# A change to a kernel

A Trainium2 kernel in raw Bass. Each change is traced through the code before it is run; then its result is given, and at the end why.

## The inputs

From the reference program:

~~~python
kernel_name = 'mk_xattn_ffn_d4_seqx_r4_a17d77'
~~~

The reference program's inputs, by name, type and shape:

~~~text
x: float32 [8, 256, 256]
ctx_1024: float32 [8, 77, 256]
fside_SxS2_0: float32 [256, 77]
L0_xattn_Wq: float32 [16, 256, 16]
L0_xattn_bq: float32 [16, 16]
L0_xattn_Wk: float32 [16, 256, 16]
L0_xattn_bk: float32 [16, 16]
L0_xattn_Wv: float32 [16, 256, 16]
L0_xattn_bv: float32 [16, 16]
L0_xattn_Wo: float32 [256, 256]
L0_xattn_bo: float32 [256]
L0_ffn_w1: float32 [1024, 256]
L0_ffn_conv_w: float32 [1024, 1, 3]
L0_ffn_conv_b: float32 [1024]
L0_ffn_w2: float32 [256, 1024]
L1_xattn_Wq: float32 [256, 256]
L1_xattn_Wk: float32 [256, 256]
L1_xattn_Wv: float32 [256, 256]
L1_xattn_Wp: float32 [256, 256]
L1_xattn_bp: float32 [256]
L1_xattn_ln_g: float32 [16]
L1_xattn_ln_b: float32 [16]
L1_ffn_in_proj_w: float32 [768, 256]
L1_ffn_in_proj_b: float32 [768]
L1_ffn_out_w: float32 [256, 256]
L1_ffn_out_b: float32 [256]
L1_ffn_gate_w: float32 [8, 256]
L1_ffn_gate_b: float32 [8]
L1_ffn_w1: float32 [8, 1024, 256]
L1_ffn_b1: float32 [8, 1024]
L1_ffn_w2: float32 [8, 256, 1024]
L1_ffn_b2: float32 [8, 256]
L1_ffn_ln1_g: float32 [256]
L1_ffn_ln1_b: float32 [256]
L1_ffn_ln2_g: float32 [256]
L1_ffn_ln2_b: float32 [256]
L2_xattn_Wq: float32 [256, 256]
L2_xattn_Wkv: float32 [256, 512]
L2_xattn_Wo: float32 [256, 256]
L2_xattn_rel_bias: float32 [32, 16]
L2_ffn_signatures_raw: float32 [64, 256]
L2_ffn_knot_values: float32 [8]
L2_ffn_temperature: float32 [1]
L2_ffn_compress_w1: float32 [256, 64]
L2_ffn_compress_b1: float32 [64]
L2_ffn_compress_w2: float32 [64, 2]
L2_ffn_compress_b2: float32 [2]
L2_ffn_spline_w1: float32 [64, 2, 16]
L2_ffn_spline_b1: float32 [64, 16]
L2_ffn_spline_w2: float32 [64, 16, 1]
L2_ffn_spline_b2: float32 [64, 1]
L2_ffn_directions: float32 [64, 256]
L2_ffn_norm_gamma: float32 [256]
L2_ffn_norm_beta: float32 [256]
L2_ffn_output_scale: float32 [1]
L3_ffn_weight: float32 [256, 256]
~~~

## The kernel

This version passes the check below. Parts that the changes do not touch are left out, as marked.

~~~python
# ... lines 1 to 3 stand in the diff
from concourse import mybir
F32 = mybir.dt.float32
BF16 = mybir.dt.bfloat16
U32 = mybir.dt.uint32
ALU = mybir.AluOpType
ACT = mybir.ActivationFunctionType
AX = mybir.AxisListType
P = 128
B = 8
S = 256
T = S // P
NT = B * T
D = 256
C = D // P
S2 = 77
H = 16
DH = D // H
# ... lines 21 to 23 left out
FC = FF // P
E = 8
G = 128
NTILES = 64
NCL = 8
TPC = NTILES // NCL
GRID = 16
COMP = 64
KNOTS = 8
BUCKETS = 32
NREL = S + S2 - 1
TABLE = 3 * GRID + GRID + 1 + D
EPS = 1e-5
ROUND = 1.5 * 2.0 ** 23
NORMS = ("ffn0", "norm2", "spline", "ctx3", "ffn3")
STAGES = ("att0", "ffn0", "att1", "qkv", "samp", "moe", "norm2", "att2", "route", "gates", "tail")
def relative_bucket(rel):
    half = BUCKETS // 2
# ... lines 42 to 51 left out
PACK1 = dict(before=P, in_w=C * 3 * D, in_b=3 * D, out_w=C * D, out_b=D, gate_w=C * E, gate_b=E, eb1=E * FC, eb2=D,
             ln1g=D, ln1b=D, ln2g=D, ln2b=D, onehot=NREL, rel=H)
PACK2 = dict(wq2=C * D, wk2=C * D, wv2=C * D, wo2=C * D,
             sig=D, knots=KNOTS, temp=1, oscale=1, cw1=C * COMP, cb1=1, cw2=2, cb2=2, table=TABLE,
             ng=D, nb=D, had=C * D, w3=C * D)
# ... lines 57 to 62 left out
        self.eng, self.sem, self.base, self.reg, self.per, self.n = eng, sem, 0, None, 0, 0
    def begin(self, reg, per):
        self.reg, self.per, self.n = reg, per, 0
# ... lines 66 to 69 left out
    def inc(self, ins):
        ins.then_inc(self.sem, 1)
        self.n += 1
        if self.reg is None:
            self.base += 1
            self.n = 0
    def sync(self):
        value = self.base + self.n
        if self.reg is not None:
            value = self.reg * self.per + value
        self.eng.wait_ge(self.sem, value)
    def link(self, ins):
        self.inc(ins)
        self.sync()
def program(nc, pack0, pack1, pack2, x_in, ctx_in, ctxT_in, w1T_in, w2T_in, ew1_in, ew2_in, out):
    with ExitStack() as ctx:
        def sb(name, shape, dt=F32):
            return ctx.enter_context(nc.sbuf_tensor(name, shape, dt))
        def sem(name):
            return ctx.enter_context(nc.semaphore(name))
        def sems(stage, *names):
            return {"stage": stage, **{n: sem(f"{stage}_{n}") for n in names}}
        X = sb("X", [P, NT, D])
        CTX = sb("CTX", [S2, B, D])
        CTXT = sb("CTXT", [P, C, B, S2])
        W0 = sb("W0", [P, N0])
        W1 = sb("W1", [P, N1])
# ... lines 97 to 99 left out
        identb = sb("identb", [P, P], BF16)
        neghalf = sb("neghalf", [P, NT * H])
        PS = ctx.enter_context(nc.psum_tensor("PS", [P, 8, 512], F32))
        assert N2 + KEEP0 <= N0, (N2 + KEEP0, N0)
        w = {}
        for tensor, pack, at in ((W0, PACK0, 0), (W1, PACK1, 0), (W0, PACK2, KEEP0)):
# ... lines 106 to 108 left out
        ident, ones, blk, iota = w["ident"], w["ones"], w["blk"], w["iota"]
        def kc(name, n):
            return w[name].rearrange("p (c n) -> p c n", c=C)
        def bank(b, n=512, at=0, parts=P):
            return PS[0:parts, b, at:at + n]
        class Cut:
            def __init__(self, tensor, at=0, end=None):
                self.t, self.at, self.end = tensor, at, end
            def __call__(self, n, parts=P, dt=F32):
                words = n if dt != BF16 else n // 2
                v = self.t[0:parts, self.at:self.at + words]
                self.at += words
                assert self.end is None or self.at <= self.end, (self.at, self.end)
                assert self.at <= self.t.shape[1], self.at
                return v.bitcast(BF16) if dt == BF16 else v
        small = sb("small", [P, 1024])
        csmall = Cut(small)
        stats = csmall(T * 6).rearrange("p (t s) -> p t s", t=T)
# ... lines 127 to 139 left out
        var_ready, rstd_ready, z_ready = (sem(n) for n in ("var_ready", "rstd_ready", "z_ready"))
        def nth(s, i):
            return i + B * NORMS.index(s["stage"])
        def ln_dve(ch, v, i, s, z, src=None):
# ... lines 144 to 172 left out
        CHUNKS = [min(P * c, HS - P) for c in range(NCH)]
# ... lines 174 to 184 left out
        QROWS = 32
# ... lines 186 to 210 left out
        cut = Cut(big, C * FF + FC * D, F_END)
# ... lines 212 to 274 left out
        def att_dve(v, ch, lay):
            s = at_
            def stats_of(j):
                b = j % 2
                if j >= 2:
                    v.wait_ge(s["z_ready"], SAMPLE(lay, j) - 1)
                for t in range(T):
                    ch.inc(v.bn_stats(a_stats[b][:, t, :], X[:, T * j + t, :]))
                ch.sync()
                for t in range(T):
                    ch.inc(v.bn_aggr(a_mv[b][:, t, :], a_stats[b][:, t, :]))
                ch.sync()
                v.tensor_scalar(a_ve[b], a_mv[b][:, :, 1], EPS, None, ALU.add).then_inc(s["var_ready"], 1)
# ... lines 288 to 319 left out
            def normed(u):
                o3 = bank(6 + u % 2, H * (DH + 1)).rearrange("p (h d) -> p h d", h=H)
                v.wait_ge(s["o_full"], PTILE(lay, u) + 1)
                if u:
                    v.wait_ge(s["on_ready"], PTILE(lay, u))
                ch.link(v.reciprocal(a_rec, o3[:, :, DH]))
                v.tensor_tensor(a_O.rearrange("p (h d) -> p h d", h=H), o3[:, :, 0:DH],
                                a_rec.unsqueeze(2).broadcast_to([P, H, DH]), ALU.mult).then_inc(s["on_ready"], 1)
# ... lines 328 to 332 left out
            def centered():
                v.wait_ge(in_ffn, 48)
                for name, wsum in zip(("wk1", "wq1"), a_wsum):
                    w3 = w[name].rearrange("p (g d) -> p g d", d=DH)
# ... lines 337 to 356 left out
            def keys_kept():
                for n in range(4):
                    m, half = n // 2, n % 2
                    v.wait_ge(s["k_psum"], 4 * lay + n + 1)
                    for w2 in range(2):
                        dst = a_KB[lay][:, m, w2, 4 * half:4 * half + 4, :].rearrange("p b s -> p (b s)")
                        src = bank(n, 4 * S2)
# ... lines 364 to 392 left out
            for u in range(NT + 1):
                i, odd = divmod(u, 2)
                if u >= 1:
                    normed(u - 1)
                if lay == 1 and odd and i + 2 < B:
                    head_normed(i + 2)
                if lay == 1 and not odd and i + 2 < B:
                    query_vars(i + 2)
                if u + 2 < NT:
                    scores(u + 2)
                if u >= 1:
# ... lines 404 to 409 stand in the diff
                        z_of(j)
                    else:
                        stats_of(j)
        def key_vars(v, ch, n):
            s = at_
            v.wait_ge(s["ksq_ready"], n + 1)
            ch.link(v.tensor_reduce(a_kvar[:, n * 2 * H:(n + 1) * 2 * H],
                                    a_ksq[:, n * 2 * D:(n + 1) * 2 * D].rearrange("p (g d) -> p g d", d=DH), AX.X, ALU.add))
# ... lines 418 to 429 left out
        def att_pool(g, lay):
# ... lines 431 to 434 left out
            def biased(j):
                bias = w["bo0" if lay == 0 else "bp1"].unsqueeze(1).broadcast_to([P, T, D])
                g.wait_ge(s["z_ready"], SAMPLE(lay, j) + 1)
                xs = X[:, T * j:T * j + T, :]
                g.tensor_tensor(xs, xs, bias, ALU.add).then_inc(s["xb_ready"], 1)
            def rstd_of(j):
                g.wait_ge(s["var_ready"], SAMPLE(lay, j) + 1)
                g.tensor_tensor(a_rstd[j % 2], a_ve[j % 2], neghalf[:, 0:T], ALU.pow).then_inc(s["rstd_ready"], 1)
# ... lines 443 to 490 left out
        def att_act(a, lay):
            s = at_
            scale = {0: DH ** -0.5, 1: 1.0, 2: 1.0}[lay]
            def taken(*key):
                a.wait_ge(s["ring_full"], ring[(lay,) + key] + 1)
            def extra(kind, j):
# ... lines 497 to 500 left out
                elif kind == "kt":
                    for m in range(C):
                        for w2 in range(2):
                            ins = a.activation(a_KB[lay][:, m, w2, j, :], bank(b, S2, m * S2), ACT.Identity,
                                               bias=a_bpar[:, w2:w2 + 1], scale=a_gpar[:, w2:w2 + 1])
# ... lines 506 to 672 left out
            def turned(u):
                pe.wait_ge(s["on_ready"], PTILE(lay, u) + 1)
                for c in range(C):
                    ins = pe.transpose(bank(6 + u % 2, P, c * P), a_O[:, c * P:(c + 1) * P], ident)
                ins.then_inc(s["ot_full"], 1)
# ... lines 678 to 724 left out
        cut = Cut(big)
# ... lines 726 to 731 left out
        cut = Cut(scr)
# ... lines 733 to 755 left out
        ffn0 = sems("ffn0", "wsum_ready", "wsum_psum", "taps_ready", "w_ready", "wide1_ready", "zT_psum", "zT_ready", "h_psum", "g_ready", "y_psum", "silu_ready", "amax_ready", "amaxT_psum",
                    "wide2_ready", "row2_psum", "row2_ready", "scaled_ready", "aq_ready", "o_psum", "o_kept")
        def ternary(ch, v, src, dst, inv):
            ch.link(v.tensor_scalar(src, src, inv, ROUND, ALU.mult, ALU.add))
            ch.link(v.tensor_scalar(src, src, ROUND, 1.0, ALU.subtract, ALU.min))
            ch.link(v.tensor_scalar(dst, src, -1.0, None, ALU.max))
# ... lines 762 to 764 left out
            def stats_of(i):
                b = i % 2
                for t in range(T):
                    ch.inc(v.bn_stats(f_stats[b][:, t, :], X[:, T * i + t, :]))
                ch.sync()
                for t in range(T):
                    ch.inc(v.bn_aggr(f_mv[b][:, t, :], f_stats[b][:, t, :]))
                ch.sync()
                v.tensor_scalar(f_ve[b], f_mv[b][:, :, 1], EPS, None, ALU.add).then_inc(var_ready, 1)
# ... lines 774 to 785 left out
                v.tensor_copy(f_wide1, f_deq.unsqueeze(2).broadcast_to([P, T, P])).then_inc(s["wide1_ready"], 1)
# ... lines 787 to 802 left out
                v.tensor_tensor(f_amax, f_top[:, 0, :], f_top[:, 1, :], ALU.max).then_inc(s["amax_ready"], 1)
# ... lines 804 to 842 left out
            v.sem_inc(s["w_ready"], 1)
# ... lines 844 to 865 left out
            def rstd_of(i):
                g.wait_ge(var_ready, i + 1)
                g.tensor_tensor(f_rstd[i % 2], f_ve[i % 2], neghalf[:, 0:T], ALU.pow).then_inc(rstd_ready, 1)
# ... lines 869 to 899 left out
            def normed(i):
                a.wait_ge(s["zT_psum"], i + 1)
                if i:
                    a.wait_ge(s["g_ready"], PAIRS * i)
                a.activation(f_row1, bank(4, S, S), ACT.Copy)
                a.activation(f_zT, bank(4).bitcast(BF16)[:, 0:C * S].rearrange("p (c s) -> p c s", c=C),
                             ACT.Copy).then_inc(s["zT_ready"], 1)
# ... lines 907 to 1024 left out
        cut = Cut(big)
# ... lines 1026 to 1029 left out
        cut = Cut(scr, FF * C + FC * D)
# ... lines 1031 to 1035 left out
        two = lambda view: [view() for _ in range(2)]
        cut = Cut(scr)
# ... lines 1038 to 1060 left out
        SLOT = sb("SLOT", [P, NT * 2], U32)
        SHARE = sb("SHARE", [P, NT, 2])
# ... lines 1063 to 1076 left out
        cut = Cut(scr, 8192)
# ... lines 1078 to 1087 left out
        qkv = sems("qkv", "var_ready", "rstd_ready", "z_ready", "zT_psum", "zT_ready", "qkv_psum", "q_evac", "v_evac", "z_kept", "bias_psum", "bias_ready")
# ... lines 1089 to 1097 left out
        def tiles(i, t=0, n=1):
# ... lines 1099 to 1117 left out
            v.tensor_scalar(q_rstd, q_mv[:, :, 1], EPS, None, ALU.add).then_inc(s["var_ready"], 1)
# ... lines 1119 to 1141 left out
            g.tensor_tensor(q_rstd, q_rstd, neghalf[:, 0:NT], ALU.pow).then_inc(s["rstd_ready"], 1)
# ... lines 1143 to 1150 left out
            a.sem_inc(s["zT_ready"], 2)
# ... lines 1152 to 1172 left out
            pe.sem_inc(s["zT_psum"], 2)
# ... lines 1174 to 1275 left out
                v.tensor_scalar(s_ve[u % 2], s_mv[u % 2][:, 1:2], EPS, None, ALU.add).then_inc(s["var_ready"], 1)
# ... lines 1277 to 1280 left out
            def normed(u):
                v.wait_ge(s["rstd_ready"], u + 1)
                v.wait_ge(s["y_taken"], turns(TAKES, u + 1))
                v.scalar_tensor_tensor(out=m_X1[:, tile_of(u), :], in0=s_yg[u % 2], scalar=s_rstd[u % 2], in1=w["ln1b"],
                                       op0=ALU.mult, op1=ALU.add).then_inc(s["x1_ready"], 1)
# ... lines 1286 to 1406 left out
            def rstd_of(u):
                g.wait_ge(s["var_ready"], u + 1)
                g.tensor_tensor(s_rstd[u % 2], s_ve[u % 2], neghalf[:, 0:1], ALU.pow).then_inc(s["rstd_ready"], 1)
# ... lines 1410 to 1485 left out
            def turned(u):
                pe.wait_ge(s["x1_ready"], u + 1)
                if u:
                    pe.wait_ge(s["xT_ready"], u)
                for c in range(C):
                    ins = pe.transpose(bank(7, P, c * P), m_X1[:, tile_of(u), c * P:(c + 1) * P], ident)
                ins.then_inc(s["xT_psum"], 1)
# ... lines 1493 to 1725 left out
            def rstd_of(i):
                g.wait_ge(var_ready, nth(s, i) + 1)
                g.tensor_tensor(n_rstd[i % 2], n_ve[i % 2], neghalf[:, 0:T], ALU.pow).then_inc(rstd_ready, 1)
# ... lines 1729 to 1771 left out
        cut = Cut(big)
        r_Z = cut(NT * D).rearrange("p (n d) -> p n d", n=NT)
        g_v, g_low, g_val, g_dif = (cut(NT * NCL) for _ in range(4))
        g_in, g_at = (cut(NT * NCL * (KNOTS - 1)).rearrange("p (n k) -> p n k", k=KNOTS - 1) for _ in range(2))
        r_OH = cut(NT * NTILES).rearrange("p (n c l) -> p n c l", n=NT, c=NCL)
        r_pick = cut(NT * NTILES)
        r_comp = cut(NT * 2).rearrange("p (n j) -> p n j", n=NT)
# ... lines 1779 to 1781 left out
        cut = Cut(scr)
# ... lines 1783 to 1791 left out
        r_h = [cut(S, parts=COMP) for _ in range(2)]
# ... lines 1793 to 1797 left out
        def route_dve(v, ch):
# ... lines 1799 to 1811 left out
            def stats_of(i):
                for t in range(T):
                    ch.inc(v.bn_stats(r_stats[i % 2][:, t, :], X[:, T * i + t, :]))
                ch.sync()
                for t in range(T):
                    ch.inc(v.bn_aggr(r_mv[i % 2][:, t, :], r_stats[i % 2][:, t, :]))
                ch.sync()
                v.tensor_scalar(r_ve[i % 2], r_mv[i % 2][:, :, 1], EPS, None, ALU.add).then_inc(s["var_ready"], 1)
            stats_of(0)
            stats_of(1)
            for i in range(B):
                v.wait_ge(s["rstd_ready"], i + 1)
# ... lines 1824 to 1832 left out
            v.tensor_tensor(r_comp, bank(3, NT * 2).rearrange("p (n j) -> p n j", n=NT), cb2, ALU.add).then_inc(s["cp_ready"], 1)
        def route_pool(g):
            s = route
            for i in range(B):
                g.wait_ge(s["var_ready"], i + 1)
                g.tensor_tensor(r_rstd[i % 2], r_ve[i % 2], neghalf[:, 0:T], ALU.pow).then_inc(s["rstd_ready"], 1)
        def route_act(a):
            s = route
            for i in range(B):
                a.wait_ge(s["zT_psum"], i + 1)
                a.activation(r_zT[i % 2], bank(0).rearrange("p (c n) -> p c n", c=C), ACT.Copy).then_inc(s["zT_ready"], 1)
                a.wait_ge(s["h_psum"], i + 1)
                a.activation(r_h[i % 2], bank(1 + i % 2, S, 0, COMP), ACT.Gelu, bias=w["cb1"][0:COMP, :]).then_inc(s["h_ready"], 1)
            a.wait_ge(s["cp_ready"], 1)
            a.activation(r_comp, r_comp, ACT.Tanh)
        def route_pe(pe):
            s = route
            cw1 = kc("cw1", COMP)
            pe.wait_ge(s["sig_ready"], 1)
            for c in range(C):
                ins = pe.transpose(bank(0, NTILES, c * NTILES), r_q[:, c * P:(c + 1) * P], ident[0:NTILES, 0:NTILES])
            ins.then_inc(s["sig_psum"], 1)
            pe.wait_ge(s["sigT_ready"], 1)
# ... lines 1856 to 1862 stand in the diff
                if i:
                    pe.wait_ge(s["zT_ready"], i)
                for t in range(T):
                    for c in range(C):
                        ins = pe.transpose(bank(0, P, c * S + t * P), r_Z[:, T * i + t, c * P:(c + 1) * P], ident)
                ins.then_inc(s["zT_psum"], 1)
                if i:
                    compressed(i - 1)
                pe.wait_ge(s["zT_ready"], i + 1)
                for k in range(C):
                    ins = pe.matmul(bank(1 + i % 2, S, 0, COMP), cw1[:, k, :], r_zT[i % 2][:, k, :], start=(k == 0), stop=(k == C - 1))
                ins.then_inc(s["h_psum"], 1)
# ... lines 1875 to 1880 left out
        def gates_dve(v, ch):
# ... lines 1882 to 1888 left out
            def calibrated(scores, turn):
                args = g_v.rearrange("p (b t c) -> p b t c", b=4, t=4) if turn == 0 else g_v.rearrange("p (n c) -> p n c", n=NT)
                v.tensor_scalar(args, scores, r_temp, -87.0, ALU.mult, ALU.max).then_inc(s["arg_ready"], 1)
                v.wait_ge(s["exp_ready"], turn + 1)
# ... lines 1893 to 1923 left out
            ch.link(v.tensor_reduce(r_sel, pick.rearrange("p n c l -> p n l c"), AX.X, ALU.add))
            first_max(calibrated(r_sel, 1), r_ohl)
            ch.link(v.tensor_tensor(r_OH, r_ohc.unsqueeze(3).broadcast_to([P, NT, NCL, TPC]),
                                    r_ohl.unsqueeze(2).broadcast_to([P, NT, NCL, TPC]), ALU.mult))
        def gates_pool(g):
            pass
        def gates_act(a):
            s = gates
# ... lines 1932 to 1949 stand in the diff
        f3_z = cut(T * D).rearrange("p (t d) -> p t d", t=T)
        f3_zT = cut(C * S).rearrange("p (c s) -> p c s", c=C)
# ... lines 1952 to 2221 stand in the diff
                sp.dma_start(out[i, :, :].rearrange("(t p) d -> p t d", p=P),
                             X[:, T * i:T * i + T, :]).then_inc(out_stored, 16)
            sp.wait_ge(out_stored, 16 * B)
        block = ctx.enter_context(nc.Block())
        @block.sync
        def _(sp):
            sp.dma_start(CTXT[:, :, :, :], ctxT_in.rearrange("(c p) b s -> p c b s", p=P)).then_inc(in_ctx, 16)
# ... lines 2229 to 2234 left out
            sp.dma_start(W1[:, :], pack1).then_inc(in_w2, 16)
# ... lines 2236 to 2241 left out
            sp.dma_start(CTX[:, :, :], ctx_in.rearrange("b s d -> s b d")).then_inc(in_ctx, 16)
# ... lines 2243 to 2380 left out
        ident=np.eye(P, dtype=np.float32), ones=np.ones((P, P), np.float32),
# ... lines 2382 to 2392 left out
        before=np.triu(np.ones((P, P), np.float32), 1),
        in_w=_rows(a["L1_ffn_in_proj_w"].T), in_b=_row(a["L1_ffn_in_proj_b"]),
        out_w=_rows(a["L1_ffn_out_w"].T), out_b=_row(a["L1_ffn_out_b"]),
# ... lines 2396 to 2408 left out
        oscale=_all(a["L2_ffn_output_scale"]), cw1=_rows(a["L2_ffn_compress_w1"]),
        cb1=_pad(a["L2_ffn_compress_b1"][:, None]), cw2=_pad(a["L2_ffn_compress_w2"]), cb2=_all(a["L2_ffn_compress_b2"]),
        table=np.concatenate([spline, spline], 0), ng=_all(a["L2_ffn_norm_gamma"]), nb=_all(a["L2_ffn_norm_beta"]),
# ... lines 2412 to 2420 left out
    for name, array in arrays.items():
        sent[name] = np.ascontiguousarray(array)
        args.append(nc.dram_tensor(name, array.shape, F32, kind="ExternalInput").ap())
# ... lines 2424 to 2427 left out
~~~

## The check

Each version is built for the chip and then run in the instruction-level simulator with its race detector on. The run must end, and the outputs must be finite and agree with the reference within bounds. A version can fail by a data race, a semaphore race, a deadlock, NaN or inf, wrong values, a read of memory that it has not written, or a refusal by the build. The simulator fills memory that was never written with NaN and refuses most reads of bytes that still belong to an earlier tile.

## Change 1, to the kernel above

~~~diff
--- before.py
+++ after.py
@@ -1,3 +1,4 @@
+import itertools
 from contextlib import ExitStack
 import numpy as np
 import concourse.bass as bass
@@ -404,6 +405,8 @@
                     residual(u - 1)
                 if lay == 0 and u == 5:
                     centered()
+                if lay == 2 and u in (12, 13):
+                    last_weights_dve(v, ch, u - 12)
                 j = i + AHEAD[lay] + 1
                 if j < B:
                     if odd:
@@ -1856,7 +1859,7 @@
             def compressed(i):
                 pe.wait_ge(s["h_ready"], i + 1)
                 for t in range(T):
-                    ins = pe.matmul(bank(3, 2, 2 * (T * i + t)), r_h[i % 2][:, t * P:(t + 1) * P], w["cw2"][0:COMP, :], start=True, stop=True)
+                    ins = pe.matmul(bank(3, 2, 2 * (t * B + i)), r_h[i % 2][:, t * P:(t + 1) * P], w["cw2"][0:COMP, :], start=True, stop=True)
                 return ins
             for i in range(B):
                 pe.wait_ge(s["z_kept"], i + 1)
@@ -1932,18 +1935,19 @@
             for turn in range(2):
                 a.wait_ge(s["arg_ready"], turn + 1)
                 a.activation(g_v, g_v, ACT.Exp, scale=-1.0).then_inc(s["exp_ready"], 1)
+                if turn == 0:
+                    last_weights_act(a)
         def gates_pe(pe):
-            pass
+            last_weights_pe(pe)
         cut = Cut(scr)
-        b_hh, b_h2 = (cut(T * GRID).rearrange("p (t g) -> p t g", t=T) for _ in range(2))
-        b_mag = cut(T)
+        b_hh, b_h2 = (cut(NT * GRID).rearrange("p (n g) -> p n g", n=NT) for _ in range(2))
+        b_mag = cut(NT)
+        b_oT, b_osT = (cut(B * P).rearrange("p (i n) -> p i n", i=B) for _ in range(2))
         b_y = cut(T * D).rearrange("p (t d) -> p t d", t=T)
-        b_xb = [cut(T * D).rearrange("p (t d) -> p t d", t=T) for _ in range(2)]
-        b_ohT = cut(P)
         b_ln = {}
         for kind in "scf":
             b_ln[kind] = (cut(T * 6).rearrange("p (t s) -> p t s", t=T), cut(T * 2).rearrange("p (t s) -> p t s", t=T),
-                          cut(T), cut(T))
+                          cut(T), cut(T), cut(T), cut(T))
         c_z = cut(T * D).rearrange("p (t d) -> p t d", t=T)
         c_zT = cut(C * S).rearrange("p (c s) -> p c s", c=C)
         c_aT = cut(S, parts=S2)
@@ -1952,270 +1956,317 @@
         h_q = cut(T * D).rearrange("p (t d) -> p t d", t=T)
         h_qb = cut(T * D, dt=BF16).rearrange("p (t d) -> p t d", t=T)
         h_qT = cut(C * S, dt=BF16).rearrange("p (c s) -> p c s", c=C)
+        h_y = [cut(T * D).rearrange("p (t d) -> p t d", t=T) for _ in range(2)]
+        cut = Cut(W1, P + PACK1["in_w"] + PACK1["in_b"] + PACK1["out_w"])
         h_n = cut(C * D).rearrange("p (c n) -> p c n", c=C)
         h_lt = cut(C * D).rearrange("p (c n) -> p c n", c=C)
         h_wb = cut(C * D, dt=BF16).rearrange("p (c n) -> p c n", c=C)
         h_w3T = cut(C * D, dt=BF16).rearrange("p (c n) -> p c n", c=C)
-        h_wide = cut(C * P).rearrange("p (c n) -> p c n", c=C)
+        h_wide = h_lt[:, :, 0:P]
         h_row = cut(D)
-        h_y = cut(T * D).rearrange("p (t d) -> p t d", t=T)
         h_wsc = csmall(C)
         h_winv = csmall(C)
         h_am = csmall(T)
-        h_sc = csmall(T)
+        h_sc = [csmall(T) for _ in range(2)]
         h_inv = csmall(T)
-        tail = sems("tail", "var_ready", "rstd_ready", "cz_ready",
-                    "fz_ready", "xb_ready", "par_psum", "par_used", "turn_psum", "turn_ready", "h_psum", "h_ready",
-                    "yc_psum", "yc_used", "w_ready", "wT_ready", "rot_psum", "q_ready", "qT_psum", "qT_ready",
+        h_round = csmall(2)
+        tail = sems("tail", "var_ready", "rstd_ready", "cz_ready", "fz_ready", "xb_ready", "par_psum", "o_psum", "o_ready",
+                    "h_psum", "h_ready", "yc_psum", "x2_ready", "w_ready", "wT_ready", "rot_psum", "q_ready", "qT_psum", "qT_ready",
                     "y3_psum", "x_ready")
+        for name, past in (("os_ready", "wide1_ready"), ("y_psum", "zT_psum"), ("y_used", "zT_ready"), ("x1_ready", "amax_ready"),
+                           ("c_psum", "amaxT_psum"), ("c_ready", "wide2_ready"), ("f_psum", "row2_psum"), ("f_ready", "row2_ready"),
+                           ("am_ready", "o_psum"), ("y3_used", "o_kept"), ("half_psum", "taps_ready")):
+            tail[name] = ffn0[past]
+        PAST = ("os_ready", "y_psum", "y_used", "x1_ready", "c_psum", "c_ready", "f_psum", "f_ready", "am_ready", "y3_used", "half_psum")
+        def at(name, n):
+            return tail[name], n + (B if name in PAST else 0)
         def tail_norms():
-            for k in range(B + 1):
-                if k < B:
-                    yield ("s", k)
-                if k >= 1:
-                    yield ("f", k - 1)
-                if k < B:
-                    yield ("c", k)
-        b_norm = {key: n for n, key in enumerate(tail_norms())}
-        def tail_turns():
-            yield ("o", 0)
-            for k in range(B + 1):
-                if k + 1 < B:
-                    yield ("o", k + 1)
-                if k >= 1:
-                    yield ("f", k - 1)
-                if k < B:
-                    yield ("c", k)
-        b_turn = {key: n for n, key in enumerate(tail_turns())}
+            yield ("s", 0)
+            for j in range(B + 1):
+                if j < B:
+                    yield ("c", j)
+                if j >= 1:
+                    yield ("f", j - 1)
+                if j + 1 < B:
+                    yield ("s", j + 1)
+        b_var = {key: n + 1 for n, key in enumerate(tail_norms())}
+        b_rstd = {key: sum(1 if kind == "s" else 2 for kind, _ in itertools.islice(tail_norms(), n + 1))
+                  for n, key in enumerate(tail_norms())}
+        def rows(i):
+            return X[:, T * i:T * i + T, :]
+        def last_weights_dve(v, ch, part):
+            w3 = kc("w3", D)
+            if part == 0:
+                ch.inc(v.memset(h_round[:, 0:1], ROUND))
+                ch.inc(v.memset(h_round[:, 1:2], -ROUND))
+                ch.link(v.tensor_reduce(h_wsc, w3, AX.X, ALU.add, apply_absolute_value=True))
+                ch.link(v.tensor_scalar(h_wsc, h_wsc, 1.0 / D, 1e-5, ALU.mult, ALU.max))
+                ch.link(v.reciprocal(h_winv, h_wsc))
+                ch.link(v.tensor_tensor(h_n, w3, h_winv.unsqueeze(2).broadcast_to([P, C, D]), ALU.mult))
+                return
+            ch.inc(v.tensor_scalar(h_lt, h_n, -0.5, None, ALU.is_lt))
+            ch.link(v.tensor_scalar(h_n, h_n, 0.5, None, ALU.is_gt))
+            ch.link(v.tensor_tensor(h_wb, h_n, h_lt, ALU.subtract))
+            v.tensor_copy(h_wide, h_wsc.unsqueeze(2).broadcast_to([P, C, P])).then_inc(tail["w_ready"], 1)
+        def last_weights_pe(pe):
+            pe.wait_ge(tail["w_ready"], 1)
+            for o in range(C):
+                for c in range(C):
+                    pe.transpose(bank(0).bitcast(BF16)[:, c * D + o * P:c * D + (o + 1) * P],
+                                 h_wb[:, o, c * P:(c + 1) * P], identb[:, :])
+                ins = pe.transpose(bank(1, P, o * P), h_wide[:, o, :], ident)
+            ins.then_inc(qkv["bias_psum"], 1)
+        def last_weights_act(a):
+            a.wait_ge(qkv["bias_psum"], 2)
+            a.activation(h_w3T, bank(0).bitcast(BF16)[:, 0:C * D].rearrange("p (c n) -> p c n", c=C), ACT.Copy)
+            a.activation(h_row, bank(1, D), ACT.Copy).then_inc(tail["wT_ready"], 1)
         def tail_dve(v, ch):
             s = tail
-            w3 = kc("w3", D)
-            def stats_of(kind, i, src):
-                stats, mv_, ve_, rstd_ = b_ln[kind]
+            def magnitudes():
+                par = PS[:, 4:8, 0:4 * (4 * GRID + 1)].rearrange("p b (t k) -> p b t k", t=4)
+                by_bank = lambda m: m.rearrange("p (b t) g -> p b t g", b=4)
+                wide = [P, 4, 4, GRID]
+                comp, hh, h2 = by_bank(r_comp), by_bank(b_hh), by_bank(b_h2)
+                mag = b_mag.rearrange("p (b t) -> p b t", b=4)
+                v.wait_ge(s["par_psum"], 1)
+                ch.inc(v.tensor_tensor(hh, par[:, :, :, 0:GRID], comp[:, :, :, 0:1].broadcast_to(wide), ALU.mult))
+                ch.link(v.tensor_tensor(h2, par[:, :, :, GRID:2 * GRID], comp[:, :, :, 1:2].broadcast_to(wide), ALU.mult))
+                ch.link(v.tensor_tensor(b_hh, b_hh, b_h2, ALU.add))
+                ch.link(v.tensor_tensor(hh, par[:, :, :, 2 * GRID:3 * GRID], hh, ALU.add))
+                ch.link(v.tensor_scalar(b_hh, b_hh, 0.0, None, ALU.max))
+                ch.link(v.tensor_tensor(hh, par[:, :, :, 3 * GRID:4 * GRID], hh, ALU.mult))
+                ch.link(v.tensor_reduce(b_mag, b_hh, AX.X, ALU.add))
+                ch.link(v.tensor_tensor(mag, par[:, :, :, 4 * GRID], mag, ALU.add))
+                ch.link(v.tensor_scalar(b_mag, b_mag, w["oscale"], None, ALU.mult))
+                flat = r_OH.rearrange("p (i t) c l -> p i t (c l)", t=T)
+                for n in range(2):
+                    half = flat[:, 4 * n:4 * n + 4, :, :]
+                    size = b_mag.rearrange("p (t i) -> p i t", t=T)[:, 4 * n:4 * n + 4, :]
+                    v.tensor_tensor(half, half, size.unsqueeze(3).broadcast_to([P, 4, T, NTILES]), ALU.mult).then_inc(s["os_ready"], 1)
+            def stats_of(kind, src):
+                stats, mv_, ve_, rstd_, nm_, nmr_ = b_ln[kind]
                 for t in range(T):
                     ch.inc(v.bn_stats(stats[:, t, :], src(t)))
                 ch.sync()
                 for t in range(T):
                     ch.inc(v.bn_aggr(mv_[:, t, :], stats[:, t, :]))
                 ch.sync()
+                if kind != "s":
+                    v.tensor_scalar(nm_, mv_[:, :, 0], -1.0, None, ALU.mult)
                 v.tensor_scalar(ve_, mv_[:, :, 1], EPS, None, ALU.add).then_inc(s["var_ready"], 1)
-            def normed(kind, i, z):
-                stats, mv_, ve_, rstd_ = b_ln[kind]
-                v.wait_ge(s["rstd_ready"], b_norm[kind, i] + 1)
-                for t in range(T):
-                    ins = v.tensor_scalar(z[:, t, :], X[:, T * i + t, :], mv_[:, t, 0:1], rstd_[:, t:t + 1], ALU.subtract, ALU.mult)
-                ins.then_inc(s[kind + "z_ready"], 1)
             def curve(i):
-                par = PS[:, 0:2, 0:TABLE]
-                comp = r_comp[:, T * i:T * i + T, :]
-                wide = [P, T, GRID]
-                v.wait_ge(s["par_psum"], i + 1)
-                ch.inc(v.tensor_tensor(b_hh, par[:, :, 0:GRID], comp[:, :, 0:1].broadcast_to(wide), ALU.mult))
-                ch.link(v.tensor_tensor(b_h2, par[:, :, GRID:2 * GRID], comp[:, :, 1:2].broadcast_to(wide), ALU.mult))
-                ch.link(v.tensor_tensor(b_hh, b_hh, b_h2, ALU.add))
-                ch.link(v.tensor_tensor(b_hh, par[:, :, 2 * GRID:3 * GRID], b_hh, ALU.add))
-                ch.link(v.scalar_tensor_tensor(out=b_hh, in0=b_hh, scalar=0.0, in1=par[:, :, 3 * GRID:4 * GRID],
-                                               op0=ALU.max, op1=ALU.mult))
-                ch.link(v.tensor_reduce(b_mag, b_hh, AX.X, ALU.add))
-                ch.link(v.tensor_tensor(b_mag, par[:, :, 4 * GRID], b_mag, ALU.add))
-                ch.link(v.tensor_scalar(b_mag, b_mag, w["oscale"], None, ALU.mult))
-                for t in range(T):
-                    ins = v.scalar_tensor_tensor(out=b_y[:, t, :], in0=par[:, t, 4 * GRID + 1:TABLE], scalar=b_mag[:, t:t + 1],
-                                                 in1=r_Z[:, T * i + t, :], op0=ALU.mult, op1=ALU.add)
-                ins.then_inc(s["par_used"], 1)
-                v.wait_ge(s["par_used"], i + 1)
-                stats_of("s", i, lambda t: b_y[:, t, :])
+                mv_ = b_ln["s"][1]
+                v.wait_ge(*at("y_psum", i + 1))
+                if i:
+                    v.wait_ge(*at("x1_ready", i))
+                stats_of("s", lambda t: bank(i % 2, D, t * D))
+                for t in range(T):
+                    ins = v.scalar_tensor_tensor(out=b_y[:, t, :], in0=bank(i % 2, D, t * D), scalar=mv_[:, t, 0:1], in1=w["ng"],
+                                                 op0=ALU.subtract, op1=ALU.mult)
+                ins.then_inc(s["y_used"], 1)
             def curve_added(i):
-                stats, mv_, ve_, rstd_ = b_ln["s"]
-                v.wait_ge(s["rstd_ready"], b_norm["s", i] + 1)
+                rstd_ = b_ln["s"][3]
+                v.wait_ge(*at("y_used", i + 1))
+                v.wait_ge(s["rstd_ready"], b_rstd["s", i])
                 v.wait_ge(s["xb_ready"], i + 1)
                 for t in range(T):
-                    ch.inc(v.scalar_tensor_tensor(out=b_y[:, t, :], in0=b_y[:, t, :], scalar=mv_[:, t, 0:1], in1=w["ng"],
-                                                  op0=ALU.subtract, op1=ALU.mult))
-                ch.sync()
-                for t in range(T):
-                    ch.inc(v.scalar_tensor_tensor(out=X[:, T * i + t, :], in0=b_y[:, t, :], scalar=rstd_[:, t:t + 1],
-                                                  in1=b_xb[i % 2][:, t, :], op0=ALU.mult, op1=ALU.add))
-                ch.sync()
-                stats_of("c", i, lambda t: X[:, T * i + t, :])
-            def context_added(i):
+                    ins = v.scalar_tensor_tensor(out=X[:, T * i + t, :], in0=b_y[:, t, :], scalar=rstd_[:, t:t + 1],
+                                                 in1=X[:, T * i + t, :], op0=ALU.mult, op1=ALU.add)
+                ins.then_inc(s["x1_ready"], 1)
+                v.wait_ge(*at("x1_ready", i + 1))
+                stats_of("c", lambda t: X[:, T * i + t, :])
+            def mixed(i):
                 v.wait_ge(s["yc_psum"], i + 1)
-                xt = X[:, T * i:T * i + T, :]
-                v.tensor_tensor(xt, bank(4).rearrange("p (t d) -> p t d", t=T), xt, ALU.add).then_inc(s["yc_used"], 1)
-                v.wait_ge(s["yc_used"], i + 1)
-                stats_of("f", i, lambda t: X[:, T * i + t, :])
+                stats_of("f", lambda t: bank(4, D, t * D))
             def rotated(i):
                 v.wait_ge(s["rot_psum"], i + 1)
-                rot = bank(5).rearrange("p (t d) -> p t d", t=T)
-                ch.link(v.tensor_reduce(h_am, rot, AX.X, ALU.max, apply_absolute_value=True))
-                ch.link(v.tensor_scalar(h_sc, h_am, 1e-5, 1.0 / 7.0, ALU.max, ALU.mult))
-                ch.link(v.reciprocal(h_inv, h_sc))
-                for t in range(T):
-                    ch.inc(v.tensor_scalar(h_q[:, t, :], rot[:, t, :], h_inv[:, t:t + 1], ROUND, ALU.mult, ALU.add))
-                ch.sync()
-                v.tensor_scalar(h_qb, h_q, ROUND, None, ALU.subtract).then_inc(s["q_ready"], 1)
-            def ternary_added(i):
+                ch.link(v.tensor_reduce(h_am, bank(5).rearrange("p (t d) -> p t d", t=T), AX.X, ALU.max, apply_absolute_value=True))
+                ch.link(v.tensor_scalar(h_sc[i % 2], h_am, 1e-5, 1.0 / 7.0, ALU.max, ALU.mult))
+                v.reciprocal(h_inv, h_sc[i % 2]).then_inc(s["am_ready"], 1)
+            def ternary(i):
                 v.wait_ge(s["y3_psum"], i + 1)
-                for t in range(T):
-                    ch.inc(v.scalar_tensor_tensor(out=h_y[:, t, :], in0=bank(7, D, t * D), scalar=h_sc[:, t:t + 1], in1=h_row,
-                                                  op0=ALU.mult, op1=ALU.mult))
-                ch.sync()
-                xt = X[:, T * i:T * i + T, :]
-                v.tensor_tensor(xt, xt, h_y, ALU.add).then_inc(s["x_ready"], 1)
-                v.wait_ge(s["x_ready"], i + 1)
-            ch.link(v.tensor_reduce(h_wsc, w3, AX.X, ALU.add, apply_absolute_value=True))
-            ch.link(v.tensor_scalar(h_wsc, h_wsc, 1.0 / D, 1e-5, ALU.mult, ALU.max))
-            ch.inc(v.tensor_copy(h_wide, h_wsc.unsqueeze(2).broadcast_to([P, C, P])))
-            ch.link(v.reciprocal(h_winv, h_wsc))
-            ch.link(v.tensor_tensor(h_n, w3, h_winv.unsqueeze(2).broadcast_to([P, C, D]), ALU.mult))
-            ch.inc(v.tensor_scalar(h_lt, h_n, -0.5, None, ALU.is_lt))
-            ch.link(v.tensor_scalar(h_n, h_n, 0.5, None, ALU.is_gt))
-            v.tensor_tensor(h_wb, h_n, h_lt, ALU.subtract).then_inc(s["w_ready"], 1)
-            for k in range(B + 2):
-                if k < B:
-                    curve(k)
-                if k >= 2:
-                    rotated(k - 2)
-                if 1 <= k <= B:
-                    context_added(k - 1)
-                if k < B:
-                    curve_added(k)
-                if 1 <= k <= B:
-                    normed("f", k - 1, f3_z)
-                if k < B:
-                    normed("c", k, c_z)
-                if k >= 2:
-                    ternary_added(k - 2)
+                if i >= 2:
+                    v.wait_ge(s["x_ready"], i - 1)
+                for t in range(T):
+                    ins = v.scalar_tensor_tensor(out=h_y[i % 2][:, t, :], in0=bank(7, D, t * D), scalar=h_sc[i % 2][:, t:t + 1],
+                                                 in1=h_row, op0=ALU.mult, op1=ALU.mult)
+                ins.then_inc(s["y3_used"], 1)
+            magnitudes()
+            curve(0)
+            for j in range(B + 3):
+                if j < B:
+                    curve_added(j)
+                if 1 <= j <= B:
+                    mixed(j - 1)
+                if j + 1 < B:
+                    curve(j + 1)
+                if 0 <= j - 2 < B:
+                    rotated(j - 2)
+                if 0 <= j - 3 < B:
+                    ternary(j - 3)
         def tail_pool(g):
             s = tail
             def rstd_of(kind, i):
-                stats, mv_, ve_, rstd_ = b_ln[kind]
-                g.wait_ge(s["var_ready"], b_norm[kind, i] + 1)
+                stats, mv_, ve_, rstd_, nm_, nmr_ = b_ln[kind]
+                g.wait_ge(s["var_ready"], b_var[kind, i])
+                if kind != "s" and i:
+                    g.wait_ge(s[kind + "z_ready"], i)
                 g.tensor_tensor(rstd_, ve_, neghalf[:, 0:T], ALU.pow).then_inc(s["rstd_ready"], 1)
+                if kind != "s":
+                    g.wait_ge(s["rstd_ready"], b_rstd[kind, i] - 1)
+                    g.tensor_tensor(nmr_, nm_, rstd_, ALU.mult).then_inc(s["rstd_ready"], 1)
             def based(i):
-                if i >= 2:
-                    g.wait_ge(s["var_ready"], b_norm["c", i - 2] + 1)
-                g.tensor_tensor(b_xb[i % 2], X[:, T * i:T * i + T, :], w["nb"].unsqueeze(1).broadcast_to([P, T, D]),
-                                ALU.add).then_inc(s["xb_ready"], 1)
+                g.tensor_tensor(rows(i), rows(i), w["nb"].unsqueeze(1).broadcast_to([P, T, D]), ALU.add).then_inc(s["xb_ready"], 1)
+            def finished(i):
+                g.wait_ge(*at("y3_used", i + 1))
+                g.wait_ge(s["x2_ready"], i + 1)
+                g.tensor_tensor(rows(i), rows(i), h_y[i % 2], ALU.add).then_inc(s["x_ready"], 1)
             based(0)
-            for k in range(B + 1):
-                if k < B:
-                    rstd_of("s", k)
-                if k >= 1:
-                    rstd_of("f", k - 1)
-                if k < B:
-                    rstd_of("c", k)
-                if k + 1 < B:
-                    based(k + 1)
+            based(1)
+            rstd_of("s", 0)
+            for j in range(B + 3):
+                if j < B:
+                    rstd_of("c", j)
+                if 1 <= j <= B:
+                    rstd_of("f", j - 1)
+                if j + 1 < B:
+                    rstd_of("s", j + 1)
+                if j + 2 < B:
+                    based(j + 2)
+                if 0 <= j - 3 < B:
+                    finished(j - 3)
         def tail_act(a):
             s = tail
+            def normed(kind, i, z, src):
+                rstd_, nmr_ = b_ln[kind][3], b_ln[kind][5]
+                a.wait_ge(s["rstd_ready"], b_rstd[kind, i])
+                if i:
+                    a.wait_ge(*at(kind + "_psum", i))
+                for t in range(T):
+                    ins = a.activation(z[:, t, :], src(t), ACT.Identity, bias=nmr_[:, t:t + 1], scale=rstd_[:, t:t + 1])
+                ins.then_inc(s[kind + "z_ready"], 1)
             def turned(kind, i):
-                a.wait_ge(s["turn_psum"], b_turn[kind, i] + 1)
-                if kind == "o":
-                    ins = a.activation(b_ohT, bank(2, P), ACT.Copy)
-                else:
-                    ins = a.activation(c_zT if kind == "c" else f3_zT, bank(2).rearrange("p (c n) -> p c n", c=C), ACT.Copy)
-                ins.then_inc(s["turn_ready"], 1)
-            turned("o", 0)
-            a.wait_ge(qkv["bias_psum"], 2)
-            a.activation(h_w3T, bank(7).bitcast(BF16)[:, 0:C * D].rearrange("p (c n) -> p c n", c=C),
-                         ACT.Copy).then_inc(s["wT_ready"], 1)
-            a.activation(h_row, bank(6, D), ACT.Copy).then_inc(s["wT_ready"], 1)
-            for k in range(B + 2):
-                if k + 1 < B:
-                    turned("o", k + 1)
-                if k >= 2:
-                    a.wait_ge(s["qT_psum"], k - 1)
-                    a.activation(h_qT, bank(6).bitcast(BF16)[:, 0:C * S].rearrange("p (c s) -> p c s", c=C),
+                a.wait_ge(*at(kind + "_psum", i + 1))
+                a.activation(c_zT if kind == "c" else f3_zT, bank(2 if kind == "c" else 6).rearrange("p (c n) -> p c n", c=C),
+                             ACT.Copy).then_inc(s[kind + "_ready"], 1)
+            for n in range(4):
+                a.wait_ge(s["o_psum"], n + 1)
+                a.activation((b_oT if n < 2 else b_osT)[:, 4 * (n % 2):4 * (n % 2) + 4, :],
+                             bank(2 + n % 2).rearrange("p (i n) -> p i n", i=4), ACT.Copy).then_inc(s["o_ready"], 1)
+            for j in range(B + 3):
+                if 0 <= j - 3 < B:
+                    a.wait_ge(s["qT_psum"], j - 3 + 1)
+                    a.activation(h_qT, bank(3, S, S).bitcast(BF16).rearrange("p (c s) -> p c s", c=C),
                                  ACT.Copy).then_inc(s["qT_ready"], 1)
-                if 1 <= k <= B:
-                    turned("f", k - 1)
-                if k < B:
-                    turned("c", k)
-                    a.wait_ge(s["h_psum"], k + 1)
+                if j < B:
+                    normed("c", j, c_z, lambda t: X[:, T * j + t, :])
+                if 1 <= j <= B:
+                    normed("f", j - 1, f3_z, lambda t: bank(4, D, t * D))
+                if j < B:
+                    turned("c", j)
+                    a.wait_ge(s["h_psum"], j + 1)
                     a.activation(c_aT, bank(3, S, 0, S2), ACT.Gelu_apprx_tanh).then_inc(s["h_ready"], 1)
+                if 1 <= j <= B:
+                    a.activation(rows(j - 1), bank(4).rearrange("p (t d) -> p t d", t=T), ACT.Copy).then_inc(s["x2_ready"], 1)
+                    turned("f", j - 1)
+                if 0 <= j - 2 < B:
+                    i = j - 2
+                    a.wait_ge(*at("am_ready", i + 1))
+                    for t in range(T):
+                        ins = a.activation(h_q[:, t, :], bank(5, D, t * D), ACT.Identity, bias=h_round[:, 0:1], scale=h_inv[:, t:t + 1])
+                    ins.then_inc(s["q_ready"], 1)
+                    a.wait_ge(s["q_ready"], 2 * i + 1)
+                    a.activation(h_qb, h_q, ACT.Identity, bias=h_round[:, 1:2]).then_inc(s["q_ready"], 1)
         def tail_pe(pe):
             pe.wait_ge(in_ctx, 32)
             s = tail
             had = kc("had", D)
+            NPAR = 4 * GRID + 1
+            def curve(i):
+                pe.wait_ge(s["o_ready"], 3 + i // 4)
+                if i >= 2:
+                    pe.wait_ge(*at("y_used", i - 1))
+                for t in range(T):
+                    lanes = slice(t * NTILES, (t + 1) * NTILES)
+                    pe.matmul(bank(i % 2, D, t * D), ident, r_Z[:, T * i + t, :], start=True, stop=False)
+                    if t:
+                        pe.wait_ge(*at("half_psum", i + 1))
+                    ins = pe.matmul(bank(i % 2, D, t * D), b_osT[lanes, i, :], w["table"][lanes, NPAR:TABLE], start=False, stop=True)
+                    if t == 0:
+                        ins.then_inc(s["half_psum"], 1)
+                ins.then_inc(s["y_psum"], 1)
             def turn(kind, i):
-                n = b_turn[kind, i]
-                if n:
-                    pe.wait_ge(s["turn_ready"], n)
-                if kind == "o":
-                    ins = pe.transpose(bank(2, P), r_OH[:, T * i:T * i + T, :, :].rearrange("p n c l -> p (n c l)"), ident)
-                else:
-                    z = c_z if kind == "c" else f3_z
-                    pe.wait_ge(s[kind + "z_ready"], i + 1)
+                z = c_z if kind == "c" else f3_z
+                pe.wait_ge(s[kind + "z_ready"], i + 1)
+                if i:
+                    pe.wait_ge(*at(kind + "_ready", i))
+                for t in range(T):
+                    for c in range(C):
+                        ins = pe.transpose(bank(2 if kind == "c" else 6, P, c * S + t * P), z[:, t, c * P:(c + 1) * P], ident)
+                ins.then_inc(s[kind + "_psum"], 1)
+            def onehots(n):
+                for i in range(4 * n, 4 * n + 4):
+                    ins = pe.transpose(bank(2 + n, P, (i % 4) * P), r_OH[:, T * i:T * i + T, :, :].rearrange("p n c l -> p (n c l)"), ident)
+                ins.then_inc(s["o_psum"], 1)
+            onehots(0)
+            onehots(1)
+            for n in range(NT):
+                if n % 8 == 0:
+                    pe.wait_ge(s["o_ready"], n // 8 + 1)
+                lanes = slice((n % T) * NTILES, (n % T + 1) * NTILES)
+                ins = pe.matmul(bank(4 + 2 * (n % T) + n // 8, NPAR, (n // T % 4) * NPAR), b_oT[lanes, n // T, :], w["table"][lanes, 0:NPAR],
+                                start=True, stop=True)
+            ins.then_inc(s["par_psum"], 1)
+            for n in range(2):
+                pe.wait_ge(*at("os_ready", n + 1))
+                onehots(n)
+            curve(0)
+            curve(1)
+            for j in range(B + 3):
+                if 0 <= j - 3 < B:
+                    i = j - 3
+                    pe.wait_ge(s["q_ready"], 2 * i + 2)
                     for t in range(T):
                         for c in range(C):
-                            ins = pe.transpose(bank(2, P, c * S + t * P), z[:, t, c * P:(c + 1) * P], ident)
-                ins.then_inc(s["turn_psum"], 1)
-            def parameters(i):
-                pe.wait_ge(s["turn_ready"], b_turn["o", i] + 1)
-                if i:
-                    pe.wait_ge(s["par_used"], i)
-                for t in range(T):
-                    ins = pe.matmul(bank(t, TABLE), b_ohT[t * NTILES:(t + 1) * NTILES, :], w["table"][t * NTILES:(t + 1) * NTILES, :],
-                                    start=True, stop=True)
-                ins.then_inc(s["par_psum"], 1)
-            turn("o", 0)
-            parameters(0)
-            pe.wait_ge(s["w_ready"], 1)
-            for o in range(C):
-                for c in range(C):
-                    pe.transpose(bank(7).bitcast(BF16)[:, c * D + o * P:c * D + (o + 1) * P],
-                                 h_wb[:, o, c * P:(c + 1) * P], identb[:, :])
-                ins = pe.transpose(bank(6, P, o * P), h_wide[:, o, :], ident)
-            ins.then_inc(qkv["bias_psum"], 1)
-            for k in range(B + 2):
-                if k + 1 < B:
-                    turn("o", k + 1)
-                    parameters(k + 1)
-                if k >= 2:
-                    i = k - 2
-                    pe.wait_ge(s["q_ready"], i + 1)
-                    if i == 0:
-                        pe.wait_ge(s["wT_ready"], 2)
-                    else:
-                        pe.wait_ge(s["qT_ready"], i)
-                    for t in range(T):
-                        for c in range(C):
-                            ins = pe.transpose(bank(6).bitcast(BF16)[:, c * S + t * P:c * S + (t + 1) * P],
+                            ins = pe.transpose(bank(3, S, S).bitcast(BF16)[:, c * S + t * P:c * S + (t + 1) * P],
                                                h_qb[:, t, c * P:(c + 1) * P], identb[:, :])
                     ins.then_inc(s["qT_psum"], 1)
                     pe.wait_ge(s["qT_ready"], i + 1)
                     if i:
-                        pe.wait_ge(s["x_ready"], i)
+                        pe.wait_ge(*at("y3_used", i))
                     for t in range(T):
                         for c in range(C):
                             ins = pe.matmul(bank(7, D, t * D), h_qT[:, c, t * P:(t + 1) * P], h_w3T[:, c, :], start=(c == 0), stop=(c == C - 1))
                     ins.then_inc(s["y3_psum"], 1)
-                if 1 <= k <= B:
-                    i = k - 1
-                    turn("f", i)
-                    pe.wait_ge(s["turn_ready"], b_turn["f", i] + 1)
+                if j < B:
+                    turn("c", j)
+                if 1 <= j <= B:
+                    turn("f", j - 1)
+                if j < B:
+                    pe.wait_ge(*at("c_ready", j + 1))
+                    for c in range(C):
+                        ins = pe.matmul(bank(3, S, 0, S2), CTXT[:, c, j, :], c_zT[:, c, :], start=(c == 0), stop=(c == C - 1))
+                    ins.then_inc(s["h_psum"], 1)
+                if 1 <= j <= B:
+                    i = j - 1
+                    pe.wait_ge(*at("f_ready", i + 1))
                     if i:
-                        pe.wait_ge(s["q_ready"], i)
+                        pe.wait_ge(s["q_ready"], 2 * i - 1)
                     for t in range(T):
                         for c in range(C):
                             ins = pe.matmul(bank(5, D, t * D), f3_zT[:, c, t * P:(t + 1) * P], had[:, c, :], start=(c == 0), stop=(c == C - 1))
                     ins.then_inc(s["rot_psum"], 1)
-                if k < B:
-                    turn("c", k)
-                    pe.wait_ge(s["turn_ready"], b_turn["c", k] + 1)
-                    if k:
-                        pe.wait_ge(s["h_ready"], k)
-                    for c in range(C):
-                        ins = pe.matmul(bank(3, S, 0, S2), CTXT[:, c, k, :], c_zT[:, c, :], start=(c == 0), stop=(c == C - 1))
-                    ins.then_inc(s["h_psum"], 1)
-                if k < B:
-                    pe.wait_ge(s["h_ready"], k + 1)
-                    if k:
-                        pe.wait_ge(s["yc_used"], k)
+                if j < B:
+                    if j:
+                        pe.wait_ge(s["x2_ready"], j)
+                    pe.wait_ge(*at("x1_ready", j + 1))
+                    pe.wait_ge(s["h_ready"], j + 1)
                     for t in range(T):
-                        ins = pe.matmul(bank(4, D, t * D), c_aT[:, t * P:(t + 1) * P], CTX[:, k, :], start=True, stop=True)
+                        pe.matmul(bank(4, D, t * D), ident, X[:, T * j + t, :], start=True, stop=False)
+                        ins = pe.matmul(bank(4, D, t * D), c_aT[:, t * P:(t + 1) * P], CTX[:, j, :], start=False, stop=True)
                     ins.then_inc(s["yc_psum"], 1)
+                if j + 2 < B:
+                    curve(j + 2)
         def out_sp(sp):
             for i in range(B):
                 sp.wait_ge(tail["x_ready"], i + 1)
~~~

### Trace

1. Hunks in order.
- `itertools` import.
- `att_dve`: `last_weights_dve` at lay 2, u = 12, 13.
- `compressed`: bank 3 column `2*(t*B+i)`, so `r_comp` becomes t-major.
- Gates stage: `last_weights_act/pe`, banks 0 and 1, `bias_psum`, `w_ready`.
- Buffers: wider `b_hh/b_h2/b_mag`, new `b_oT/b_osT/h_round`, doubled `h_y/h_sc`, weight buffers moved into `W1`.
- Eleven `ffn0` semaphores reused at offset B.
- Tail rewritten on four engines, banks 0 to 7.

2. Does the `W1` cut fit, and what does it cover? It starts at 128+1536+768+512 = 2944 and takes 512+512+256+256+256 = 1792 words, ending at 4736. `PACK1` sums to 4852+8·FC, which is larger. The att2 writes (`h_n`, `h_lt`, `h_wb`, 2944 to 4224) cover `out_b` through the norm parameters, whose printed use (`ln1b`) lies in a stage before att2. `onehot` starts at 4504+8·FC and is touched only by `h_row`, written in gates. `scr` shrinks by about 166 words; `small` grows by 4.

3. `last_weights_dve`. The memsets and `h_lt` use `ch.inc`, each closed by the next `ch.link`. `h_wide` aliases `h_lt`; its copy follows `ch.link(v.tensor_tensor(h_wb, h_n, h_lt, ...))`, so the read has ended. PE waits `w_ready` 1 and ACT waits `bias_psum` 2, the constant of the passing code. `wT_ready` is no longer awaited, so `h_w3T`, `h_row` and banks 0, 1 rest on the stage boundary. That code and the score banks of `gates_dve` are left out.

4. Do the layouts agree? For n = 2i+t the parameter matmul goes to bank 4+2t+i//4, column slot i%4. n=0: bank 4 slot 0. n=9 (i=4, t=1): bank 7 slot 0. n=15: bank 7 slot 3. In `par` the flat index is 4·(bank−4)+slot = 8t+i, equal to the new `r_comp` index `t*B+i`. `size` uses `"p (t i) -> p i t"`, matching `flat`. Four slots of 65 make 260 columns, all written. Lanes 0–63 land in banks 4, 5 and lanes 64–127 in banks 6, 7, as the Trainium skill, PSUM, demands of different row tiles.

5. One-hots. `b_oT[:, i]` for i<4 needs `o_ready` 1 (waited at n=0) and for i≥4 needs 2 (waited at n=8). These waits also free banks 2, 3 for the second `onehots`. DVE scales `r_OH` in place after `par_psum`, which follows the first transposes; matmuls complete in program order per that same page. `curve` waits `o_ready` 3 for i<4 and 4 for i≥4. The first `h` matmul into bank 3 waits `c_ready`, raised by ACT after its fourth copy on a strict FIFO queue.

6. Accumulation in `curve`. In bank i%2, t=0 runs identity with start, then the lane matmul with stop; the start of t=1 clears bits only after that group has closed. The two half-row matmuls are separated by `half_psum`. Bank reuse: `curve(2)` waits `y_used` 1, `curve(7)` waits 6, the readers of samples 0 and 5. Bank 4 has the same pattern, guarded by `x2_ready` j and, at j=0, by `os_ready`. The sum is Z + mag·direction as before.

7. Counters. Order s0, c0, s1, c1, f0, s2: `b_var` 1 to 6, `b_rstd` 1, 3, 4, 6, 8, 9. DVE issues curve(0); c0, s1; c1, f0, s2, and Pool follows the same order with one increment for s and two for the others. The Pool self-wait `b_rstd - 1` gives 2 for c0, its own pow.

8. Can DVE overwrite `ve_/nm_` while Pool reads them? `curve_added(j)` waits `b_rstd["s", j]`, which follows c(j−1) and f(j−2) in Pool. At j=8, `mixed(7)` has no such wait. It waits `yc_psum` 8; PE waited `x2_ready` 7, raised by ACT after `normed("f", 6)`, which waited `b_rstd["f", 6]`. That chain closes it. Pool rewrites `rstd_/nmr_` behind `cz_ready/fz_ready` i. `b_y` is rewritten behind `x1_ready` i.

9. X rows. Pool adds `nb` (`xb_ready`), DVE updates (`x1_ready`), PE reads after `x1_ready` j+1. ACT overwrites rows(j−1) after `normed("f")`, which descends from `yc_psum` j, hence after PE's read. DVE's statistics and ACT's reads of bank 4 are ordered by the same chain. `finished` waits `x2_ready` and `y3_used`; `h_y[i%2]` waits `x_ready` i−1, which is finished(i−2).

10. Bank 3 shared by `h` and `qT`. In PE trip j the transposes follow `h_ready` j, waited in trip j−1; the `h` matmul follows `qT_ready` j−2, waited earlier in the same trip. The 256 words give 512 bf16 = C·S. Checked at j=3, 7 and 10, with no overlap with an ACT read.

11. Quantiser. The rotation matmul i waits `q_ready` 2i−1, the first ACT group of sample i−1, which came after `am_ready`; this frees bank 5 and, through `rot_psum`, `h_inv`. `h_q` and `h_qb` of sample i are written at the end of ACT trip i+2, whose start waited `qT_psum` i, behind `q_ready` 2i. `h_sc[i%2]` is written in trip i+2, after `ternary(i-2)` in trip i+1 and a link. `h_round` is written in att2.

12. Cycle? Trip j of ACT needs `am_ready` j−1 from DVE trip j, which needs `y_psum` j+2, `yc_psum` j and `rot_psum` j−1, all from PE trip j−1. PE's wait on `q_ready` 2j−3 comes after it has raised `c_psum`, `f_psum` and `h_psum`, so ACT can reach that increment. `ternary(j-3)` needs only the start of PE trip j. `curve(j+2)` needs DVE trip j−1. Every wait points backwards.

13. Operand legality. Each DVE instruction has at most one PSUM input, with three free dimensions at most. Pool touches only SBUF.

14. Offset B. Each reused semaphore must stand at exactly 8 after ffn0. `zT_psum` is waited at i+1 per sample, which fits. The increments of `taps_ready`, `o_psum`, `o_kept`, `amaxT_psum`, `row2_*` and `wide2_ready` are left out.

15. Weighing. No printed line yields a fault. The open points are unseen: the ffn0 counts (fewer than 8 would hang, more would race), the stage boundaries, and the gates score banks. The riskiest new printed access is the second half-row matmul into bank i%2, closed by `pe.wait_ge(*at("half_psum", i + 1))`; next comes the shared bank 3, closed by `h_ready` and `qT_ready`. The version is expected to pass.

Verdict before the run: it passes the check (chance of passing: 64 in 100).

### Result

The version passed the check. It also gave the right result on a Trainium2 chip.

## Why change 1 passed

A near version failed with a data race:

~~~text
PsumBankConflict: PSUM bank conflict (core 0): PE WRITE(PS) and the earlier PE WRITE(PS) both use PSUM bank 4, partitions 0-31, and nothing orders them: the earlier instruction is PE instruction #4107 and engine PE is only synchronized with PE instructions through #4102. PSUM collision: two Tensor Engine matmuls from different row tiles (stationary operands at SBUF partitions 0 and 64, tiling mode 64x128) write the same PSUM bank quadrant (partitions 0-127 and 0-127) without ordering. The PE array runs different row tiles of one tiling mode concurrently; on trn2 this is NRT error 1004 (PSUM_COLLISION) at 4 or more fp32 columns per matmul and silently wrong sums at 1-2 columns.
[cut]
~~~

From that version to this one:

~~~diff
--- before.py
+++ after.py
@@ -1860,5 +1860,5 @@
                 pe.wait_ge(s["h_ready"], i + 1)
                 for t in range(T):
-                    ins = pe.matmul(bank(3, 2, 2 * (T * i + t)), r_h[i % 2][:, t * P:(t + 1) * P], w["cw2"][0:COMP, :], start=True, stop=True)
+                    ins = pe.matmul(bank(3, 2, 2 * (t * B + i)), r_h[i % 2][:, t * P:(t + 1) * P], w["cw2"][0:COMP, :], start=True, stop=True)
                 return ins
             for i in range(B):
@@ -1976,7 +1976,7 @@
         for name, past in (("os_ready", "wide1_ready"), ("y_psum", "zT_psum"), ("y_used", "zT_ready"), ("x1_ready", "amax_ready"),
                            ("c_psum", "amaxT_psum"), ("c_ready", "wide2_ready"), ("f_psum", "row2_psum"), ("f_ready", "row2_ready"),
-                           ("am_ready", "o_psum"), ("y3_used", "o_kept")):
+                           ("am_ready", "o_psum"), ("y3_used", "o_kept"), ("half_psum", "taps_ready")):
             tail[name] = ffn0[past]
-        PAST = ("os_ready", "y_psum", "y_used", "x1_ready", "c_psum", "c_ready", "f_psum", "f_ready", "am_ready", "y3_used")
+        PAST = ("os_ready", "y_psum", "y_used", "x1_ready", "c_psum", "c_ready", "f_psum", "f_ready", "am_ready", "y3_used", "half_psum")
         def at(name, n):
             return tail[name], n + (B if name in PAST else 0)
@@ -2039,9 +2039,9 @@
                 ch.link(v.tensor_tensor(mag, par[:, :, :, 4 * GRID], mag, ALU.add))
                 ch.link(v.tensor_scalar(b_mag, b_mag, w["oscale"], None, ALU.mult))
-                flat = r_OH.rearrange("p n c l -> p n (c l)")
+                flat = r_OH.rearrange("p (i t) c l -> p i t (c l)", t=T)
                 for n in range(2):
-                    half = slice(n * NT // 2, (n + 1) * NT // 2)
-                    v.tensor_tensor(flat[:, half, :], flat[:, half, :], b_mag[:, half].unsqueeze(2).broadcast_to([P, NT // 2, NTILES]),
-                                    ALU.mult).then_inc(s["os_ready"], 1)
+                    half = flat[:, 4 * n:4 * n + 4, :, :]
+                    size = b_mag.rearrange("p (t i) -> p i t", t=T)[:, 4 * n:4 * n + 4, :]
+                    v.tensor_tensor(half, half, size.unsqueeze(3).broadcast_to([P, 4, T, NTILES]), ALU.mult).then_inc(s["os_ready"], 1)
             def stats_of(kind, src):
                 stats, mv_, ve_, rstd_, nm_, nmr_ = b_ln[kind]
@@ -2190,5 +2190,9 @@
                     lanes = slice(t * NTILES, (t + 1) * NTILES)
                     pe.matmul(bank(i % 2, D, t * D), ident, r_Z[:, T * i + t, :], start=True, stop=False)
+                    if t:
+                        pe.wait_ge(*at("half_psum", i + 1))
                     ins = pe.matmul(bank(i % 2, D, t * D), b_osT[lanes, i, :], w["table"][lanes, NPAR:TABLE], start=False, stop=True)
+                    if t == 0:
+                        ins.then_inc(s["half_psum"], 1)
                 ins.then_inc(s["y_psum"], 1)
             def turn(kind, i):
@@ -2211,5 +2215,5 @@
                     pe.wait_ge(s["o_ready"], n // 8 + 1)
                 lanes = slice((n % T) * NTILES, (n % T + 1) * NTILES)
-                ins = pe.matmul(bank(4 + n // 4, NPAR, (n % 4) * NPAR), b_oT[lanes, n // T, :], w["table"][lanes, 0:NPAR],
+                ins = pe.matmul(bank(4 + 2 * (n % T) + n // 8, NPAR, (n // T % 4) * NPAR), b_oT[lanes, n // T, :], w["table"][lanes, 0:NPAR],
                                 start=True, stop=True)
             ins.then_inc(s["par_psum"], 1)
~~~

The weakest place is the new parameter loop in `tail_pe`. It alternates `lanes` between partitions 0–63 and 64–127 of `b_oT`, so consecutive matmuls come from different row tiles, with no wait between n=0 and n=1. The Trainium skill, PSUM, states the deciding rule: different row tiles may not write one bank at the same time, and software must order them. The message says the same.

The near version wrote `bank(4 + n // 4, ...)`: n=0 to 3 all land in bank 4. That fits the message: bank 4, "stationary operands at SBUF partitions 0 and 64". The message gives instruction numbers only (#4107, #4102), so it does not name the exact pair within n=0 to 3.

This version writes `bank(4 + 2 * (n % T) + n // 8, ...)`: t=0 goes to banks 4, 5 and t=1 to banks 6, 7. The kernel before the change was safe the same way, with `bank(t, TABLE)`. The flat order becomes 8t+i, so `r_comp` must follow with `2 * (t * B + i)` and `size` with `"p (t i) -> p i t"`.

`curve` puts both row tiles into bank `i % 2`; `pe.wait_ge(*at("half_psum", i + 1))` orders them. The near version lacked that wait too; its failure there is not run.

The trace in hindsight. The forecast was right. Step 4 decided it: it computed bank 4+2t+i//4, put the two lane halves in banks 4, 5 and 6, 7, and matched the 8t+i order. Step 6 closed the same hazard in `curve` with `half_psum`. One bound in step 2 is too wide: the att2 writes end at 4224, before `ln2b`, which starts at 4248+8·FC, so they do not cover all the norm parameters.

Steps 2, 3 and 14 rested on left-out lines: readers of the reused `W1` range, the stage boundaries that replace the `wT_ready` wait, the gates score banks, and the `ffn0` counts behind offset B. The pass with the race detector on settles these doubts for the simulated run.

To carry over. When a change packs matmuls whose operands start at different SBUF partitions (here 0 and 64) into shared PSUM banks, compute the bank of each one. Two row tiles of one tiling mode need separate banks (or bank quadrants), or a semaphore wait or an explicit drain between them, and any reordering of slots must be followed by every reader of that layout.
